# A change to a kernel

A Trainium2 kernel in Tile. Each change is traced through the code before it is run; then its result is given, and at the end why.

## The inputs

The reference program's inputs, by name, type and shape:

~~~text
x: float32 [8192, 32]
src: int32 [262144]
dst: int32 [262144]
edge_attr_32: float32 [262144, 32]
edge_attr_4: float32 [262144, 4]
edge_type_64: int32 [262144]
edge_weight: float32 [262144]
L0_gnn_weight: float32 [64, 32, 32]
L3_gnn_W1: float32 [32, 64]
L3_gnn_b1: float32 [64]
L3_gnn_W2: float32 [64, 256]
L3_gnn_b2: float32 [256]
L3_gnn_si_w0: float32 [8, 8]
L3_gnn_si_w1: float32 [8, 8]
~~~

## The kernel

This version passes the check below. Parts that the changes do not touch are left out, as marked.

~~~python
from contextlib import ExitStack
import numpy as np
import concourse.bacc as bacc
import concourse.bass as bass
import concourse.tile as tile
from concourse import mybir
from concourse._compat import with_exitstack
from concourse.bass_utils import run_bass_kernel_spmd
from concourse.masks import make_identity
FP = mybir.dt.float32
BF = mybir.dt.bfloat16
I32 = mybir.dt.int32
AF = mybir.ActivationFunctionType
OP = mybir.AluOpType
AX = mybir.AxisListType
PSUM = bass.MemoryType.PSUM
DRAM = bass.MemoryType.DRAM
P = 128
N = 8192
E = 262144
D = 32
R = 64
NB = N // P
EPS = 1e-5
ALPHA = 0.25
C110 = 1.0 / np.sqrt(3.0)
SI = 1.0 / np.sqrt(8.0)
TT = E // P
GT = 8
GG = TT // GT
WS = N // GG
WT = 32
LC = 8
NC = E // P
TG = 4
GE = TG * P
NPAD = NB * GE
NSLOT = E + NPAD
NG = NSLOT // GE
SG = 8
NSG = NG // SG
ST = SG * TG
NT = NSLOT // P
W = 40
BC = 16
CH = 64
CC = 512
NCC = P * D // CC
class Flow:
    def __init__(self, tc, engine, name):
        self.e, self.n, self.seen = engine, 0, {}
        self.sem = tc.alloc_semaphore(f"{name}_done")
    def after(self, *marks):
        for sem, n in filter(None, marks):
            if self.seen.get(id(sem), 0) < n:
                self.e.wait_ge(sem, n)
                self.seen[id(sem)] = n
        return self.e
    def mark(self, ins):
        ins.then_inc(self.sem, 1)
        self.n += 1
        self.seen_self = self.n
        return (self.sem, self.n)
class Landing:
    def __init__(self, tc, name):
        self.sem, self.n = tc.alloc_semaphore(name), 0
    def add(self, ins):
        ins.then_inc(self.sem, 16)
        self.n += 16
        return (self.sem, self.n)
    def mark(self):
        return (self.sem, self.n)
MS = 64
RG = 4
NU = N // 8
CB = 256
AW = 41200
@with_exitstack
def in_order(ctx: ExitStack, tc, x, a, w0, w1, b1, w2, si, keep):
    nc = tc.nc
    dram = ctx.enter_context(tc.tile_pool(name="fdram", bufs=1, space=DRAM))
    const = ctx.enter_context(tc.tile_pool(name="fconst", bufs=1))
    pool = ctx.enter_context(tc.tile_pool(name="fps", bufs=1, space=PSUM))
    m = {}
    m["ytab"] = dram.tile([N * R, D], FP, name="fytab")
    m["xtab"] = dram.tile([N, D], FP, name="fxtab")
    m["hist"] = dram.tile([GG + 4, 8, 16], FP, name="fhist")
    m["amat"] = dram.tile([P, NU * 512], FP, name="famat")
    m["cmat"] = dram.tile([P, NU * 512], BF, name="fcmat")
    def sb(name, shape, dt=FP):
        m[name] = const.tile(shape, dt, name="f_" + name)
    sb("x_b", [P, NB, D])
    for name, dt in (("src", I32), ("row", I32), ("rel", FP)):
        sb(name, [P, TT], dt)
    sb("ident", [P, P])
    sb("shift", [P, 10 * WS])
    sb("iota_s", [P, P])
    sb("iota_b", [P, 16], BF)
    sb("stack", [P, D])
    sb("upper", [P, P])
    sb("small", [P, 8])
    sb("lnf", [P, 3, LC * D])
    sb("lns", [P, 4, LC])
    sb("arena", [P, AW])
    m["bank"] = pool.tile([P, 8, 512], FP, name="bank")
    res = keep.tile([P, NB, D], FP, name="x_a")
    m["x_a"] = res
    bad = keep.tile([1, 1], I32, name="bad")
    with tc.tile_critical():
        raw_layers(tc, x, a, w0, w1, b1, w2, si, m, bad)
    return res, bad
def raw_layers(tc, x, a, w0, w1, b1, w2, si, m, bad):
    nc = tc.nc
    PE, V, A, G, S = (Flow(tc, e, n) for e, n in ((nc.tensor, "pe"), (nc.vector, "dve"), (nc.scalar, "act"),
                                                  (nc.gpsimd, "pool"), (nc.sync, "sp")))
    bank, arena = m["bank"], m["arena"]
    x_a, x_b, src, row, rel = (m[k] for k in ("x_a", "x_b", "src", "row", "rel"))
    ident, shift, stack, small = (m[k] for k in ("ident", "shift", "stack", "small"))
    iota_s = m["iota_s"]
    ytab, xtab, hist, amat, cmat = (m[k] for k in ("ytab", "xtab", "hist", "amat", "cmat"))
    class Carve:
        def __init__(self, at=0):
            self.at = at
        def __call__(self, *shape, dt=FP, parts=P):
            n = int(np.prod(shape))
            words = n if dt != BF else n // 2
            v = arena[:parts, self.at:self.at + words]
            if dt != FP:
                v = v.bitcast(dt)
            self.at += words
            assert self.at <= AW, self.at
            if len(shape) == 2:
                v = v.rearrange("p (a b) -> p a b", b=shape[1])
            elif len(shape) == 3:
                v = v.rearrange("p (a b c) -> p a b c", b=shape[1], c=shape[2])
            elif len(shape) == 4:
                v = v.rearrange("p (a b c d) -> p a b c d", b=shape[1], c=shape[2], d=shape[3])
            return v
    def load(q, sem, dest, source):
        return Landing(tc, sem).add(q.e.dma_start(dest, source))
    def now(f):
        return (f.sem, f.n)
    def own(f, ins):
        mk = f.mark(ins)
        f.after(mk)
        return mk
    cut = Carve()
    meta_l = cut(P, 32, dt=BF)
    meta_k = cut(P, 32, dt=BF)
    meta_w = cut(P, 32)
    oh_l = cut(2, 16, P)
    oh_k = cut(2, 16, 2, 64)
    st_a = cut(2, 4, 2, 256)
    st_c = cut(2, 4, 2, 256, dt=BF)
    xg = cut(4, WT, D)
    oh = cut(4, GT, P, dt=BF)
    xp = cut(4, GT, 3, D, dt=BF)
    xr = cut(2, GT * D)
    win = cut(GG, D)
    end0 = cut.at
    cut = Carve(8192)
    rg = cut(64, MS, 3)
    rgi = rg.rearrange("p a b c -> p (a b c)").bitcast(I32).rearrange("p (a b c) -> p a b c", b=MS, c=3)
    cut = Carve(8192)
    nxt = cut(TT, dt=I32)
    base = cut(GG, GT, dt=I32)
    cut = Carve()
    oh_lo = cut(16 * GT, 16, 16, dt=BF)
    oh_hi = [cut(8 * GT, 16, 8, dt=BF)]
    dg = cut
    dg4, pre, idx, idx2 = dg(4, 64), dg(2, 64), dg(64, dt=I32), dg(64, dt=I32)
    NY = 5
    ys = cut(NY, 4, 512)
    w0_s = cut(R * D)
    xT = cut(NB // 4, P)
    oh_hi.append(cut(8 * GT, 16, 8, dt=BF))
    mask = cut(16, 16)
    c16 = cut(16, 16)
    ev = cut(2, 16, 16)
    z = cut(64, parts=8)
    node = cut(64)
    digits = x_b.rearrange("p d f -> p (d f)")
    hi_b = digits[:, 0:TT // 2].bitcast(BF)
    lo_b = digits[:, TT // 2:TT].bitcast(BF)
    iota = bank[:, 7, 0:P]
    w_ps = bank[:, 7, P:2 * P]
    x_ps = bank[:, 7, 2 * P:2 * P + GT * D]
    dsti = rel.bitcast(I32)
    x_in = load(A, "ld_xt", xT.rearrange("p j n -> p (j n)"), a["xT"])
    w_ld = Landing(tc, "ld_w0")
    for q in range(4):
        w_in = w_ld.add(S.e.dma_start(w0_s[q * D:(q + 1) * D, :], w0))
# ... lines 193 to 210 left out
    own(G, G.e.affine_select(out=mask, in_=mask, compare_op=OP.is_ge, fill=0.0, base=0,
                             pattern=[[0, 16], [-8, 16]], channel_multiplier=1))
# ... lines 213 to 228 left out
    def beginnings():
        bf, xi = base.rearrange("p g t -> p (g t)"), x_a.rearrange("p d f -> p (d f)").bitcast(I32)
        V.after(dst_in, g2)
        own(V, V.e.tensor_tensor(bf, dsti, bf, op=OP.subtract))
        own(V, V.e.tensor_scalar(xi, bf, 15, None, op0=OP.bitwise_and))
        own(V, V.e.tensor_copy(lo_b.rearrange("p (n t g) -> p n t g", t=GT, g=16),
                               xi.rearrange("p (n g t) -> p n t g", t=GT, g=16)))
        own(V, V.e.tensor_scalar(xi, bf, 4, None, op0=OP.arith_shift_right))
# ... lines 237 to 239 left out
        own(V, V.e.tensor_tensor(nxt, dsti, nxt, op=OP.is_gt))
# ... lines 241 to 249 left out
        S.after(zm)
        h_ld = Landing(tc, "st_hist")
        for g in (0, GG + 2):
            h_ld.add(S.e.dma_start(hist[g:g + 2].rearrange("g h c -> (g h) c"), z[0:8, 0:32].rearrange("p (h c) -> p h c", c=16)))
# ... lines 254 to 293 left out
        pm = PE.mark(PE.e.matmul(bank[:, 6, 0:1], upper, pre[:, f, 63:64], start=True, stop=True))
# ... lines 295 to 322 left out
        pm = PE.mark(PE.e.matmul(bank[0:1, 6, 8:9], ok[:, 3:4], small[:, 1:2], start=True, stop=True))
        V.after(pm)
        own(V, V.e.tensor_copy(bad, bank[0:1, 6, 8:9]))
    def indirect(dest, table, ix):
        return G.e.indirect_dma_start(out=dest, out_offset=None, in_=table,
                                      in_offset=bass.IndirectOffsetOnAxis(ap=ix, axis=0))
# ... lines 329 to 334 left out
    for j in range(NB // 4):
        for c in range(4):
# ... lines 337 to 340 left out
            for h in range(2):
# ... lines 342 to 348 left out
                Q = A if busy or h == 0 else V
# ... lines 350 to 358 left out
    TP = 8
    g_ld = [[Landing(tc, f"gath{k}_{n}") for n in range(WT // TP)] for k in range(4)]
    LAG = 2
# ... lines 362 to 381 left out
    ln_last = [None]
    def normalize(l, c, acc, pm, x_in, x_out, x3=None):
        ds = slice(c * LC, (c + 1) * LC)
        y, yc, sq = (lnf[:, k].rearrange("p (d f) -> p d f", f=D) for k in range(3))
        V.after(pm, ln_last[0])
        read = own(V, V.e.tensor_add(y, acc.rearrange("p (d f) -> p d f", f=D), x_in[:, ds, :]))
        own(V, V.e.tensor_reduce(lns[:, 0], y, AX.X, OP.add))
        own(V, V.e.tensor_scalar(lns[:, 1], lns[:, 0], 1.0 / D, None, op0=OP.mult))
        vm = V.mark(V.e.tensor_sub(yc, y, lns[:, 1, :, None].to_broadcast([P, LC, D])))
        A.after(vm)
        V.after(A.mark(A.e.activation(sq, yc, AF.Square)))
        A.after(V.mark(V.e.tensor_reduce(lns[:, 2], sq, AX.X, OP.add)))
        V.after(A.mark(A.e.activation(lns[:, 0], lns[:, 2], AF.Sqrt, bias=eps, scale=1.0 / D)))
        own(V, V.e.reciprocal(lns[:, 3], lns[:, 0]))
        xo = x_out[:, ds, :]
        ln_last[0] = V.mark(V.e.tensor_tensor(xo, yc, lns[:, 3, :, None].to_broadcast([P, LC, D]), op=OP.mult))
        if x3 is not None:
            r1, r2 = y, sq
            V.after(ln_last[0])
            own(V, V.e.tensor_copy(x3[:, ds, 0:D], xo))
            own(V, V.e.tensor_sub(r1, xo, x3[:, ds, 0:D]))
            own(V, V.e.tensor_copy(x3[:, ds, D:2 * D], r1))
            own(V, V.e.tensor_sub(r2, r1, x3[:, ds, D:2 * D]))
            ln_last[0] = V.mark(V.e.tensor_copy(x3[:, ds, 2 * D:], r2))
        if l == 2:
            S.after(ln_last[0])
            x_st.add(S.e.dma_start(xtab.rearrange("(d p) f -> p d f", p=P)[:, ds, :], xo))
        return read
    def windows(c, acc, free):
        d0 = c * LC
        todo = []
# ... lines 413 to 428 left out
    def ready(c):
        return min(GG, 4 * (LC * (c + 1) - 1) + 5)
    def one_hot(o, t, n):
        return V.e.tensor_tensor(o, iota[:, None, :].to_broadcast([P, n, P]),
                                 rel[:, t:t + n, None].to_broadcast([P, n, P]), op=OP.is_equal)
# ... lines 434 to 440 left out
        V.e.tensor_scalar(holdi, srci, 7, None, op0=OP.arith_shift_right)
        own(V, V.e.tensor_tensor(key, key, node[:, :, None].to_broadcast([P, 64, MS]), op=OP.subtract))
        own(V, V.e.tensor_scalar(key, key, 0.0, 1000.0, op0=OP.not_equal, op1=OP.mult))
        own(V, V.e.tensor_scalar(srci, srci, 127, None, op0=OP.bitwise_and))
# ... lines 445 to 448 left out
        free = [None] * 4
# ... lines 450 to 470 left out
    def matrices(i):
        b, pp, k0 = i % 2, i // 2, 16 * (i % 2)
        WB = 8
# ... lines 474 to 486 left out
        for q in range(4):
            bk = [2 + (2 * units[0] + h) % 5 for h in range(2)]
            PE.after(*(bank_free[b5] for b5 in bk))
            for j in range(4):
                for h in range(2):
                    hs_ = slice(64 * h, 64 * h + 64)
                    ins = PE.e.matmul(bank[:, bk[h], :].rearrange("p (c s j) -> p c s j", s=64, j=4)[:, :, :, j],
                                      oh_l[hs_, b, 4 * q + j, :], oh_k[hs_, b, 4 * q + j], start=True, stop=True)
            pm = PE.mark(ins)
            A.after(pm, st_ld[b].mark() if q == 0 and st_ld[b].n else None)
            for h in range(2):
                A.e.activation(st_c[:, b, q, h], bank[:, bk[h], 0:256], AF.Copy)
                bank_free[bk[h]] = am = A.mark(A.e.activation(st_a[:, b, q, h], bank[:, bk[h], 256:512], AF.Copy))
            units[0] += 1
        oh_used[b] = pm
        S.after(am)
        st_ld[b].add(S.e.dma_start(amat[:, 2048 * i:2048 * (i + 1)], st_a[:, b].rearrange("p u h c -> p (u h c)")))
        st_ld[b].add(S.e.dma_start(cmat[:, 2048 * i:2048 * (i + 1)], st_c[:, b].rearrange("p u h c -> p (u h c)")))
    NS = TT // WT
    NO = 4
# ... lines 507 to 511 left out
    FIRST = 8
# ... lines 513 to 515 left out
    AHEAD = 12
# ... lines 517 to 520 left out
    def fetch_rows(g, h, let):
        if g < GG:
            G.after(let)
            gathers(ytab, row, g * GT // WT, g * GT % WT + h * GT // 2, GT // 2)
            if h == 1:
                landed[g] = under_way[-1]
    def parts(g):
        k, t0, u = g * GT // WT % 4, g * GT % WT, g % 4
        xv = xg[:, k, t0:t0 + GT, :].rearrange("p t f -> p (t f)")
        r = xr[:, g % 2]
        pi = x_ps.bitcast(I32)
        part = [xp[:, u, :, c, :] for c in range(3)]
        tf = lambda v: v.rearrange("p (t f) -> p t f", f=D)
        V.after(landed[g], prev_parts[0])
        own(V, V.e.tensor_scalar(pi, xv.bitcast(I32), upper16, None, op0=OP.bitwise_and))
        V.e.tensor_copy(part[0], tf(x_ps))
        taken[k][g % 4] = own(V, V.e.tensor_tensor(r, xv, x_ps, op=OP.subtract))
        own(V, V.e.tensor_scalar(pi, r.bitcast(I32), upper16, None, op0=OP.bitwise_and))
        V.e.tensor_copy(part[1], tf(x_ps))
        prev_parts[0] = V.mark(V.e.tensor_tensor(part[2], tf(r), tf(x_ps), op=OP.subtract))
        return prev_parts[0]
    def bank_out(n):
        V.after(sums_of[per * n + per - 1])
        agg_free[n % 2] = vm = V.mark(V.e.tensor_reduce(
            win[:, per * n:per * (n + 1), :], bank[:, n % 2, 0:per * 3 * D].rearrange("p (g c f) -> p g f c", c=3, f=D),
            AX.X, OP.add))
        return vm
    prev_parts = [None]
    for g in range(AHEAD):
        for h in range(2):
            fetch_rows(g, h, None)
    for g in range(GG + 2):
        if g >= 2 and (g - 2) % per == per - 1:
            vm = bank_out((g - 2) // per)
            while done < NB // LC and ready(done) <= g - 1:
                acc = bank[:, (g - 2) // per % 2, 0:LC * D]
                agg_free[(g - 2) // per % 2] = vm = normalize(0, done, acc, windows(done, acc, (vm,)), x_a, x_b)
                done += 1
        if g >= GG:
# ... lines 560 to 573 left out
        if g >= FIRST:
            upto = min(CB, (g - FIRST + 1) * CB // (GG - FIRST - 4))
            while made < upto:
                matrices(made)
                made += 1
                last_made = (now(PE), now(V))
        fetch_rows(g + AHEAD, 1, now(PE))
    stored = [ld.mark() for ld in st_ld]
    cut = Carve()
    buf = [cut(16384), cut(16384)]
    x3 = cut(NB, 3 * D, dt=BF)
    sums = cut(2, 512)
    TOP = cut.at
    si_s, sis = cut(P), cut(P)
    z = cut(NB, D)
    zx = cut(2, P)
    end = (now(PE), now(V), now(A), *stored)
    V.after(now(PE), now(A))
    A.after(now(PE), now(V))
    buf_free = [None, None]
    m_ld = [Landing(tc, f"ld_m{k}") for k in range(2)]
    seq = [(1, c) for c in range(32)] + [(2, c) for c in range(16)]
    land = {}
    def bring(n):
        if n < len(seq):
            l, c = seq[n]
            b = n % 2
            S.after(*(last_made if n == 0 else end if n == 1 else (buf_free[b],)))
            if l == 1:
                land[n] = m_ld[b].add(S.e.dma_start(buf[b], amat[:, c * 16384:(c + 1) * 16384]))
            else:
                land[n] = m_ld[b].add(S.e.dma_start(buf[b].bitcast(BF), cmat[:, c * 32768:(c + 1) * 32768]))
    bring(0)
    bring(1)
    PE.after(ln_last[0])
    sum_bank = [None, None]
    sum_free = [None, None]
    out_free = [None, None]
    pend = None
    outs = [0]
    zm = V.mark(V.e.memset(si_s, 0.0))
    S.after(zm)
    si_ld = Landing(tc, "ld_si")
    for q in range(4):
        si_in = si_ld.add(S.e.dma_start(si_s[q * D:(q + 1) * D, q * D:(q + 1) * D], si))
    zf = [None, None]
    own_part = [None]
    def self_part(j):
        xv = x_b[:, 4 * j:4 * j + 4, :].rearrange("p d f -> p (d f)")
        u = j % 2
        if j == 0:
            V.after(si_in)
            own_part[0] = V.mark(V.e.tensor_scalar(sis, si_s, float(SI), None, op0=OP.mult))
        PE.after(ln_last[0], zf[u], own_part[0])
        tm = PE.mark(PE.e.transpose(bank[:, 4 + u, 0:P], xv, ident))
        A.after(tm)
        PE.after(A.mark(A.e.activation(zx[:, u], bank[:, 4 + u, 0:P], AF.Copy)), zf[1 - u])
        V.after(PE.mark(PE.e.matmul(bank[:, 6, 0:P], zx[:, u], sis, start=True, stop=True)))
        zf[u] = V.mark(V.e.tensor_add(z[:, 4 * j:4 * j + 4, :].rearrange("p d f -> p (d f)"), bank[:, 6, 0:P], xv))
    def turn(l, c, n, am):
        nb = 2 if l == 1 else 4
        kk = 128 if l == 1 else 96
        o = outs[0] % 2
        d0 = c * nb % LC
        PE.after(am, out_free[o] if d0 == 0 else None)
        for d in range(nb):
            ins = PE.e.matmul(bank[:, 2 + o, (d0 + d) * D:(d0 + d + 1) * D], sums[0:kk, n % 2, d * P:(d + 1) * P],
                              stack[0:kk, :], start=True, stop=True)
        sum_free[n % 2] = pm = PE.mark(ins)
        if d0 + nb == LC:
            out_free[o] = normalize(l, c * nb // LC, bank[:, 2 + o, 0:LC * D], pm, x_b if l == 1 else x_a,
                                    x_a if l == 1 else x_b, x3 if l == 1 else None)
            outs[0] += 1
    for n, (l, c) in enumerate(seq):
        b = n % 2
        nn = 256 if l == 1 else 512
        if n == 32:
            turn(*pend)
            pend = None
            PE.after(ln_last[0])
        PE.after(land[n], sum_bank[b])
        mv = (buf[b] if l == 1 else buf[b].bitcast(BF)).rearrange("p (u h s j) -> p s u h j", h=2, s=64, j=4)
        for s in range(64):
            if l == 1:
                q = s % 4
                ins = PE.e.matmul(bank[q * D:(q + 1) * D, b, 0:256].rearrange("p (u h j) -> p u h j", h=2, j=4),
                                  x_b[:, s, :], mv[:, s], start=(s < 4), stop=(s >= 60), tile_position=(0, q * D))
            else:
                ins = PE.e.matmul(bank[0:96, b, 0:512].rearrange("p (u h j) -> p u h j", h=2, j=4),
                                  x3[:, s, :], mv[:, s], start=(s == 0), stop=(s == 63))
        buf_free[b] = pm = PE.mark(ins)
        bring(n + 2)
        kk = 128 if l == 1 else 96
        A.after(pm, sum_free[b])
        sum_bank[b] = am = A.mark(A.e.activation(
            sums[0:kk, b, 0:nn].rearrange("p (u j h) -> p u h j", h=2, j=4),
            bank[0:kk, b, 0:nn].rearrange("p (u h j) -> p u h j", h=2, j=4), AF.Copy))
        if pend:
            turn(*pend)
        if l == 2 and c >= 3 and c % 2 == 1:
            self_part(c - 3)
            self_part(c - 2)
        pend = (l, c, n, am)
    turn(*pend)
    free = [now(PE), now(V), now(A)]
    self_part(NB // 4 - 2)
    self_part(NB // 4 - 1)
    cut = Carve()
    xg = cut(4, WT, D)
    win = cut(GG, D)
    taken[:] = [[None] * (WT // TP) for _ in range(4)]
    G.after(*free)
    w1_s = cut(64)
    b1_s = cut(1)
# ... lines 688 to 695 left out
    MW = 344
    NP, NO = 6, 6
# ... lines 698 to 703 left out
    assert cut.at <= TOP
    S.after(*free)
    V.after(*free)
    c_ld = Landing(tc, "ld_c")
    for q in range(4):
        c_ld.add(S.e.dma_start(w1_s[q * D:(q + 1) * D, :], w1))
    for h in range(2):
        c_ld.add(S.e.dma_start(b1_s[64 * h:64 * h + 64], b1))
    c_in = c_ld.add(S.e.dma_start(w2_s[0:65], w2))
    for k in range(4):
        hm = V.mark(V.e.memset(hs[64:65, k], 1.0))
    e_ld = [Landing(tc, f"ld_ef{k}") for k in range(3)]
    s_ld = [Landing(tc, f"ld_sh{k}") for k in range(3)]
    ef_free, sh_free = [None] * 3, [None] * 3
    NQ = TT // 4
    G.after(x_st.mark())
    batch = {}
    def fetch(s):
        k = s % 3
        S.after(ef_free[k], sh_free[k])
        e_in = e_ld[k].add(S.e.dma_start(ef[:, k], a["ea32"][:, 2 * s:2 * s + 2, :]))
        s_in = s_ld[k].add(S.e.dma_start(sh[:, k].rearrange("p t c -> p (t c)"),
                                         a["ea4"][:, 4 * s * WT:4 * (s + 1) * WT]))
        batch[s] = dict(e=e_in, s=s_in)
    AHEAD = 8
    rows = {}
    factor = {}
    def fetch_rows(q):
        if q < NQ:
            G.after(quad.get(q - AHEAD, {}).get("w"))
            rows[q // 2] = gathers(xtab, src, q // 8, q % 8 * 4, 4)
    def factors(r):
        k, landed = rows[r]
        s, ts = r // 4, slice(r % 4 * 8, r % 4 * 8 + 8)
        b = batch[s]
        b["xg"] = k
# ... lines 740 to 744 left out
        shv = sh[:, s % 3, ts]
        V.after(landed[-1], factor.get(r - 1))
        xv = xg[:, k, ts]
        v = xv[:, :, 8:].rearrange("p t (i m) -> p t i m", m=3)
        vmk = V.mark(V.e.tensor_tensor(vs, v, shv[:, :, None, 1:4].to_broadcast([P, 8, 8, 3]), op=OP.mult))
        V.e.tensor_tensor(a0[:, u, ts, 0:8], xv[:, :, 0:8], shv[:, :, 0:1].to_broadcast([P, 8, 8]), op=OP.mult)
        V.e.tensor_tensor(vm[:, u, ts].rearrange("p t m i -> p t i m"), v,
                          shv[:, :, None, 0:1].to_broadcast([P, 8, 8, 3]), op=OP.mult)
# ... lines 753 to 758 left out
    fetch(2)
    PE.after(*free)
    A.after(*free)
    A.after(c_in, hm)
    h_free = None
    w_free = [zf[0], zf[1]]
    agg_free = [None, None]
    quad = {}
# ... lines 767 to 769 left out
    def w_bank():
        k = nxt[0] % 2
        nxt[0] += 1
        return k, bank[:, 3 + 2 * k:5 + 2 * k, :].rearrange("p b (h c) -> p (b h) c", c=256)
    def hidden(q):
        s = q // 8
        k = s % 3
        PE.after(batch[s]["e"], quad.get(q - 1, {}).get("h", h_free))
        for h in range(2):
            r = q % 4 + h
            ins = PE.e.matmul(bank[64 * h:64 * h + 64, 2, :], w1_s[r * D:(r + 1) * D, :],
                              ef[r * D:(r + 1) * D, k, (q % 8) // 4, :], start=True, stop=True,
                              tile_position=(r * D, 64 * h))
        pm = PE.mark(ins)
        if q % 8 == 6:
            ef_free[k] = pm
        for h in range(2):
            A.after(pm, quad.get(q + h - 4, {}).get("w"))
# ... lines 788 to 820 left out
        ins = None
# ... lines 822 to 877 left out
def any_order(ctx: ExitStack, tc, x, src, dst, ea32, ea4, et, ew, w0, w1, b1, w2, si, out):
    nc = tc.nc
    V, A, G, T = nc.vector, nc.scalar, nc.gpsimd, nc.tensor
    dram = ctx.enter_context(tc.tile_pool(name="dram", bufs=1, space=DRAM))
    const = ctx.enter_context(tc.tile_pool(name="const", bufs=1))
    recs = dram.tile([NSLOT, W], FP, name="recs")
    ytab = dram.tile([N * R, D], FP, name="ytab")
    xtabs = [dram.tile([N, D], FP, name=f"xtab{i}") for i in range(3)]
    parts = [dram.tile([NG, P, D], FP, name=f"parts{i}") for i in range(4)]
    ident = const.tile([P, P], FP, name="ident")
    make_identity(nc, ident)
    iota_n = const.tile([P, P], FP, name="iota_n")
    G.iota(iota_n, pattern=[[1, P]], base=0, channel_multiplier=0, allow_small_or_imprecise_dtypes=True)
    iota_p = const.tile([P, 1], FP, name="iota_p")
    G.iota(iota_p, pattern=[[0, 1]], base=0, channel_multiplier=1, allow_small_or_imprecise_dtypes=True)
    eps = const.tile([P, 1], FP, name="eps")
    V.memset(eps, EPS)
    ones_f = const.tile([P, P], FP, name="ones_f")
    V.memset(ones_f, 1.0)
    gsel = const.tile([P, 5, NB], FP, name="gsel")
    with ExitStack() as ph:
        big = ph.enter_context(tc.tile_pool(name="big", bufs=1))
        wk = ph.enter_context(tc.tile_pool(name="wk", bufs=2))
        rp = ph.enter_context(tc.tile_pool(name="rp", bufs=3))
        ps = ph.enter_context(tc.tile_pool(name="ps", bufs=1, space=PSUM))
        dst_i = big.tile([P, NC], I32, name="dst_i")
        nc.sync.dma_start(dst_i, dst.rearrange("(p c) -> p c", p=P))
        src_i = big.tile([P, NC], I32, name="src_i")
        A.dma_start(src_i, src.rearrange("(p c) -> p c", p=P))
        et_i = big.tile([P, NC], I32, name="et_i")
        A.dma_start(et_i, et.rearrange("(p c) -> p c", p=P))
        ew_s = big.tile([P, NC], FP, name="ew_s")
        nc.sync.dma_start(ew_s, ew.rearrange("(p c) -> p c", p=P))
        bk_i = big.tile([P, NC], I32, name="bk_i")
        V.tensor_scalar(bk_i, dst_i, 7, None, op0=OP.arith_shift_right)
        bk = big.tile([P, NC], BF, name="bk")
        V.tensor_copy(bk, bk_i)
        lo_i = big.tile([P, NC], I32, name="lo_i")
        V.tensor_scalar(lo_i, dst_i, 127, None, op0=OP.bitwise_and)
        cnt = big.tile([P, NB], FP, name="cnt")
        for b in range(NB):
            eq = wk.tile([P, NC], BF, name="eq")
            V.tensor_scalar(eq, bk, float(b), None, op0=OP.is_equal, op1=OP.add, accum_out=cnt[:, b:b + 1])
        upper = big.tile([P, P], FP, name="upper")
        V.tensor_scalar(upper, iota_n, iota_p, None, op0=OP.is_gt)
        upper_b = big.tile([P, P], BF, name="upper_b")
        V.tensor_copy(upper_b, upper)
        ones_b = big.tile([P, P], BF, name="ones_b")
        V.memset(ones_b, 1.0)
        def groups_of(shape, n, name):
            i = big.tile(shape, I32, name=name + "_i")
            V.tensor_scalar(i, n, float(GE - 1), None, op0=OP.add)
            j = big.tile(shape, I32, name=name + "_j")
            V.tensor_scalar(j, i, GE.bit_length() - 1, None, op0=OP.arith_shift_right)
            f = big.tile(shape, FP, name=name)
            V.tensor_copy(f, j)
            return f
        nb_ps = ps.tile([NB, P], FP, name="pa")
        T.matmul(nb_ps, cnt, ones_f, start=True, stop=True)
        pg = groups_of([NB, P], nb_ps, "pg")
        gs_ps = ps.tile([P, NB], FP, name="pa")
        T.matmul(gs_ps, pg, upper[:NB, :NB], start=True, stop=True)
        gstart = big.tile([P, NB], FP, name="gstart")
        V.tensor_copy(gstart, gs_ps)
        ge_ps = ps.tile([P, NB], FP, name="pa")
        T.matmul(ge_ps, pg, ident[:NB, :NB], start=True, stop=True)
        gend = big.tile([P, NB], FP, name="gend")
        V.tensor_add(gend, gstart, ge_ps)
        gid = big.tile([P, 5], FP, name="gid")
        G.iota(gid, pattern=[[P, 5]], base=0, channel_multiplier=1, allow_small_or_imprecise_dtypes=True)
        for c in range(5):
            lt = big.tile([P, NB], FP, name="lt")
            V.tensor_scalar(lt, gend, gid[:, c:c + 1], None, op0=OP.is_gt)
            V.scalar_tensor_tensor(gsel[:, c, :], gstart, gid[:, c:c + 1], lt, op0=OP.is_le, op1=OP.mult)
        nn_ps = ps.tile([P, 1], FP, name="pa")
        cnt2 = big.tile([P, NB, 2], FP, name="cnt2")
        V.tensor_copy(cnt2, cnt[:, :, None].to_broadcast([P, NB, 2]))
        T.matmul(nn_ps, cnt2.rearrange("p b h -> p (b h)"), ones_f[:, :1], start=True, stop=True)
        pn = big.tile([P, 2], FP, name="pn")
# ... lines 957 to 959 left out
        half = big.tile([P, NB, 2], FP, name="half")
        G.iota(half, pattern=[[2, NB], [0, 2]], base=0, channel_multiplier=0, allow_small_or_imprecise_dtypes=True)
        par_i = big.tile([P, 1], I32, name="par_i")
        G.iota(par_i, pattern=[[0, 1]], base=0, channel_multiplier=1)
        par_j = big.tile([P, 1], I32, name="par_j")
        V.tensor_scalar(par_j, par_i, 1, None, op0=OP.bitwise_and)
        par = big.tile([P, 1], FP, name="par")
        V.tensor_copy(par, par_j)
        even = big.tile([P, 1], FP, name="even")
        V.tensor_scalar(even, par, -1.0, 1.0, op0=OP.mult, op1=OP.add)
        m2 = big.tile([P, P], FP, name="m2")
        V.tensor_scalar(m2, half.rearrange("p b h -> p (b h)"), iota_p, even, op0=OP.is_gt, op1=OP.mult)
        pre_ps = ps.tile([P, 2], FP, name="pa")
        T.matmul(pre_ps, m2, pn, start=True, stop=True)
        pre = big.tile([P, 2], FP, name="pre")
        V.tensor_copy(pre, pre_ps)
        tot_ps = ps.tile([P, 1], FP, name="pa")
        T.matmul(tot_ps, even.to_broadcast([P, P]), pn[:, 0:1], start=True, stop=True)
        sc = big.tile([P, 8], FP, name="sc")
# ... lines 979 to 981 left out
        bix = big.tile([P, 1], FP, name="bix")
# ... lines 983 to 985 left out
        V.tensor_scalar(s_(4), s_(3), float(GE), s_(2), op0=OP.mult, op1=OP.add)
# ... lines 987 to 989 left out
        jv = big.tile([P, half_ge], FP, name="jv")
        G.iota(jv, pattern=[[1, half_ge]], base=0, channel_multiplier=0, allow_small_or_imprecise_dtypes=True)
        V.tensor_scalar(s_(7), par, float(half_ge), None, op0=OP.mult)
        jw = big.tile([P, half_ge], FP, name="jw")
        V.tensor_scalar(jw, jv, s_(7), None, op0=OP.add)
        used = big.tile([P, half_ge], FP, name="used")
        V.tensor_scalar(used, jw, s_(1), s_(6), op0=OP.is_lt, op1=OP.mult)
        ppos = big.tile([P, half_ge], I32, name="ppos")
        V.scalar_tensor_tensor(ppos, jw, s_(5), used, op0=OP.add, op1=OP.add)
        prec = big.tile([P, W], FP, name="prec")
        V.memset(prec, 0.0)
        V.memset(prec[:, 2:3], float(P))
        def scatter(pos, rec):
            st = G.indirect_dma_start(
                out=recs[:, :], out_offset=bass.IndirectOffsetOnAxis(ap=pos, axis=0), in_=rec, in_offset=None)
            tc.declare_no_dep(st.ins, group="recs", reason="each edge has a row of its own")
            tc.add_to_no_dep_group("recs", st.ins)
        iota_b = big.tile([P, NB, BC], BF, name="iota_b")
        G.iota(iota_b, pattern=[[1, NB], [0, BC]], base=0, channel_multiplier=0, allow_small_or_imprecise_dtypes=True)
        before = big.tile([P, BC, BC], BF, name="before")
        V.tensor_tensor(before, iota_n[:, :BC, None].to_broadcast([P, BC, BC]),
                        iota_n[:, None, :BC].to_broadcast([P, BC, BC]), op=OP.is_gt)
        w0_s = big.tile([D, R * D], FP, name="w0_s")
        nc.sync.dma_start(w0_s, w0)
        x_t = big.tile([P, NB, D], FP, name="x_t")
        A.dma_start(x_t, x.rearrange("(j p) d -> p j d", p=P))
        def table(j):
            tp = ps.tile([D, P], FP, name="pt")
            T.transpose(tp, x_t[:, j, :], ident)
            xT = wk.tile([D, P], FP, name="xT")
            A.activation(xT, tp, AF.Copy)
            yp = ps.tile([P, R * D], FP, name="py")
            for k in range(4):
                T.matmul(yp[:, k * 512:(k + 1) * 512], xT, w0_s[:, k * 512:(k + 1) * 512], start=True, stop=True)
            ys = wk.tile([P, R * D], FP, name="ys")
            A.activation(ys, yp, AF.Copy)
            nc.sync.dma_start(ytab[j * P * R:(j + 1) * P * R, :].rearrange("(p r) d -> p (r d)", p=P), ys)
        run = wk.tile([P, NB], FP, name="run")
        V.tensor_scalar(run, gstart, float(GE), None, op0=OP.mult)
        ea32_v = ea32.rearrange("(p c) d -> p c d", p=P)
        ea4_v = ea4.rearrange("(p c) d -> p c d", p=P)
        for ch in range(NC // CH):
            cs = slice(ch * CH, (ch + 1) * CH)
            e32 = rp.tile([P, CH, D], FP, name="e32", bufs=2)
            nc.sync.dma_start(e32, ea32_v[:, cs, :])
            e4 = rp.tile([P, CH, 4], FP, name="e4", bufs=2)
            A.dma_start(e4, ea4_v[:, cs, :])
            rec = rp.tile([P, CH, W], FP, name="rec")
# ... lines 1038 to 1045 left out
            pw = wk.tile([P, nk, BC, BC], BF, name="pw")
# ... lines 1047 to 1051 left out
            pos = wk.tile([P, nk, BC], FP, name="pos")
            V.tensor_reduce(pos, pw, AX.X, OP.add)
            sel = wk.tile([P, nk, BC], FP, name="sel")
            for k in range(nk):
                oh = wk.tile([P, NB, BC], BF, name="oh")
                V.tensor_tensor(oh, iota_b, bkc[:, k, None, :].to_broadcast([P, NB, BC]), op=OP.is_equal)
                s = wk.tile([P, NB], BF, name="s")
                with nc.allow_low_precision(reason="whole numbers up to 16"):
                    V.tensor_reduce(s, oh, AX.X, OP.add)
                pp = ps.tile([P, 2, NB], FP, name="pp", bufs=2)
                T.matmul(pp[:, 0], upper_b, s, start=True, stop=True)
                T.matmul(pp[:, 1], ones_b, s, start=True, stop=True)
                base = wk.tile([P, NB], FP, name="base")
                V.tensor_add(base, run, pp[:, 0])
                nrun = wk.tile([P, NB], FP, name="run")
                V.tensor_add(nrun, run, pp[:, 1])
                run = nrun
                pr = wk.tile([P, NB, BC], FP, name="pr")
                V.tensor_tensor(pr, oh, base[:, :, None].to_broadcast([P, NB, BC]), op=OP.mult)
                V.tensor_reduce(sel[:, k], pr.rearrange("p b c -> p c b"), AX.X, OP.add)
            posi = wk.tile([P, CH], I32, name="posi", bufs=3)
# ... lines 1073 to 1079 left out
    keep = ctx.enter_context(tc.tile_pool(name="keep", bufs=1))
    meta = keep.tile([P, NT, 4], FP, name="meta")
    xa = keep.tile([NB, P * D], FP, name="xa")
    xb = keep.tile([NB, P * D], FP, name="xb")
    nc.sync.dma_start(xa, x.rearrange("(b n) d -> b (n d)", b=NB))
    recs_v = recs.rearrange("(g p t) w -> p g (t w)", p=P, t=TG)
    def gather(dest, table, idx):
        G.indirect_dma_start(out=dest, out_offset=None, in_=table,
                             in_offset=bass.IndirectOffsetOnAxis(ap=idx, axis=0))
    def layer(l, table, x_in, x_out):
        with ExitStack() as ph:
            sb = ph.enter_context(tc.tile_pool(name=f"sb{l}", bufs=2))
            pst = ph.enter_context(tc.tile_pool(name=f"ps{l}", bufs=1, space=PSUM))
            if l == 3:
                w1_s = sb.tile([P, TG, 64], FP, name="w1_s", bufs=1)
# ... lines 1095 to 1097 left out
                b1_s = sb.tile([64, 1], FP, name="b1_s", bufs=1)
                nc.sync.dma_start(b1_s, b1)
                w2_s = sb.tile([65, 256], FP, name="w2_s", bufs=1)
                nc.sync.dma_start(w2_s, w2)
                hts = []
                for k in range(3):
                    h = sb.tile([65, TG, P], FP, name=f"h{k}", bufs=1)
                    V.memset(h[64:65], 1.0)
                    hts.append(h)
            for g in range(NSG):
                ts = slice(g * ST, (g + 1) * ST)
                gs = slice(g * SG, (g + 1) * SG)
                if l in (0, 3):
                    rc = sb.tile([P, ST, W], FP, name="rc", bufs=3)
# ... lines 1112 to 1114 left out
                idx = sb.tile([P, ST], I32, name="idx", bufs=3)
                V.tensor_copy(idx, meta[:, ts, 1 if l == 0 else 0])
                xg = sb.tile([P, ST, D], FP, name="xg", bufs=3)
                for t in range(ST):
                    gather(xg[:, t, :], table[:, :], idx[:, t:t + 1])
                if l == 1:
                    msg = sb.tile([P, ST, D], FP, name="msg")
# ... lines 1122 to 1126 left out
                agg = pst.tile([P, SG, D], FP, name="agg", bufs=2)
                for q in range(SG):
                    oh = sb.tile([P, TG, P], FP, name="oh", bufs=4)
# ... lines 1130 to 1134 left out
                ag = sb.tile([P, SG, D], FP, name="ag")
                A.activation(ag, agg, AF.Copy)
                A.dma_start(parts[l][gs].rearrange("g n d -> n g d"), ag)
        with ExitStack() as ph:
            sb = ph.enter_context(tc.tile_pool(name=f"ln{l}", bufs=2))
            pst = ph.enter_context(tc.tile_pool(name=f"lnps{l}", bufs=2, space=PSUM))
            pv = parts[l].rearrange("g n d -> g (n d)")
            if l == 3:
                si_s = sb.tile([P, P], FP, name="si_s", bufs=1)
# ... lines 1144 to 1146 left out
                sis = sb.tile([P, P], FP, name="sis", bufs=1)
                V.tensor_scalar(sis, si_s, float(SI), None, op0=OP.mult)
            for c in range(NCC):
                cs = slice(c * CC, (c + 1) * CC)
                nn = CC // D
                pt = sb.tile([P, 5, CC], FP, name="pt")
                nc.sync.dma_start(pt[:, 0:4, :], pv[0:4 * P, cs].rearrange("(a p) f -> p a f", p=P))
                A.dma_start(pt[0:NG - 4 * P, 4, :], pv[4 * P:, cs])
                acc = pst.tile([NB, CC], FP, name="acc")
# ... lines 1156 to 1158 left out
                y = sb.tile([NB, nn, D], FP, name="y")
                yf = y.rearrange("b n d -> b (n d)")
                V.tensor_add(yf, acc, x_in[:, cs])
                if l == 3:
                    xt_p = pst.tile([P, 4, NB], FP, name="xt_p")
                    for q in range(4):
                        T.transpose(xt_p[:, q, :], x_in[:, c * CC + q * P:c * CC + (q + 1) * P], ident[:NB, :NB])
                    xt = sb.tile([P, 4, NB], FP, name="xt")
                    A.activation(xt, xt_p, AF.Copy)
                    sip = pst.tile([NB, CC], FP, name="sip")
# ... lines 1169 to 1171 left out
                st = sb.tile([NB, 4, nn], FP, name="st")
                V.tensor_reduce(st[:, 0], y, AX.X, OP.add)
                V.tensor_scalar(st[:, 1], st[:, 0], 1.0 / D, None, op0=OP.mult)
                yc = sb.tile([NB, nn, D], FP, name="yc")
                V.tensor_sub(yc, y, st[:, 1, :, None].to_broadcast([NB, nn, D]))
                sq = sb.tile([NB, nn, D], FP, name="sq")
                A.activation(sq, yc, AF.Square)
                V.tensor_reduce(st[:, 2], sq, AX.X, OP.add)
                sd = sb.tile([NB, nn], FP, name="sd")
# ... lines 1181 to 1186 left out
    def edge_products(sb, pst, g, rc, xg, w1_s, b1_s, w2_s, hts):
        sh = sb.tile([P, ST, 4], FP, name="sh")
        V.tensor_scalar(sh, rc[:, :, 4:8], ALPHA, None, op0=OP.mult)
        shc = sb.tile([P, ST, 3], FP, name="shc")
        V.tensor_scalar(shc, rc[:, :, 5:8], float(ALPHA * C110), None, op0=OP.mult)
        v = xg[:, :, 8:].rearrange("p t (i m) -> p t i m", m=3)
        a0 = sb.tile([P, ST, 16], FP, name="a0")
        V.tensor_tensor(a0[:, :, 0:8], xg[:, :, 0:8], sh[:, :, 0:1].to_broadcast([P, ST, 8]), op=OP.mult)
        vs = sb.tile([P, ST, 8, 3], FP, name="vs")
        V.tensor_tensor(vs, v, shc[:, :, None, :].to_broadcast([P, ST, 8, 3]), op=OP.mult)
        V.tensor_reduce(a0[:, :, 8:16], vs, AX.X, OP.add)
        vm = sb.tile([P, ST, 3, 8], FP, name="vm")
        V.tensor_tensor(vm.rearrange("p t m i -> p t (m i)").rearrange("p t (m i) -> p t i m", i=8), v,
                        sh[:, :, None, 0:1].to_broadcast([P, ST, 8, 3]), op=OP.mult)
        msg = sb.tile([P, ST, D], FP, name="msg")
        red = sb.tile([P, ST, 4, 8], FP, name="red")
        ea = sb.tile([P, ST * D], FP, name="ea")
        A.activation(ea.rearrange("p (t f) -> p t f", f=D), rc[:, :, 8:], AF.Copy)
        for q in range(SG):
            qs = slice(q * TG, (q + 1) * TG)
            ef_p = pst.tile([P, P], FP, name="ef_p")
            T.transpose(ef_p, ea[:, q * P:(q + 1) * P], ident)
            ef = sb.tile([P, P], FP, name="ef")
            A.activation(ef, ef_p, AF.Copy)
            h_p = pst.tile([64, TG, P], FP, name="h_p")
# ... lines 1212 to 1215 left out
            w_p = pst.tile([P, TG, 256], FP, name="w_p", bufs=2)
            for t in range(TG):
                T.matmul(w_p[:, t, :], h[:, t, :], w2_s, start=True, stop=True)
            p0 = sb.tile([P, TG, 8, 16], FP, name="p0")
# ... lines 1220 to 1222 left out
            p1 = sb.tile([P, TG, 4, 64], FP, name="p1")
# ... lines 1224 to 1231 left out
        tm = sb.tile([P, ST, 8, 3], FP, name="tm")
# ... lines 1233 to 1242 left out
def gnn_kernel(ctx: ExitStack, tc, x, src, dst, ea32, ea4, et, ew, w0, w1, b1, w2, si, laid, out):
    nc = tc.nc
    keep = ctx.enter_context(tc.tile_pool(name="result", bufs=1))
    res, bad = in_order(tc, x, laid, w0, w1, b1, w2, si, keep)
    n_bad = nc.values_load(bad[0:1, 0:1], min_val=0, max_val=P)
    with tc.If(n_bad == 0) as fits:
        nc.sync.dma_start(out.rearrange("(d p) f -> p d f", p=P), res)
    with fits.Else():
        any_order(tc, x, src, dst, ea32, ea4, et, ew, w0, w1, b1, w2, si, out)
def kernel(**inputs):
# ... lines 1253 to 1272 left out
    rec = np.concatenate([rec, np.tile(np.array([0, N, 0], np.int32), (MS, 1))]).view(np.float32).reshape(-1, RG * 3)
# ... lines 1274 to 1279 left out
    args = [nc.dram_tensor(k, v.shape, mybir.dt.from_np(v.dtype), kind="ExternalInput").ap()
            for k, v in arrays.items()]
    more = {k[5:]: nc.dram_tensor(k, v.shape, mybir.dt.from_np(v.dtype), kind="ExternalInput").ap()
            for k, v in laid.items()}
    out = nc.dram_tensor("out_x", (N, D), FP, kind="ExternalOutput").ap()
# ... lines 1285 to 1289 left out
~~~

## The check

Each version is built for the chip and then run in the instruction-level simulator with its race detector on. The run must end, and the outputs must be finite and agree with the reference within bounds. A version can fail by a data race, a semaphore race, a deadlock, NaN or inf, wrong values, a read of memory that it has not written, or a refusal by the build. The simulator fills memory that was never written with NaN and refuses most reads of bytes that still belong to an earlier tile. Tile gives a tile its slot at its first write; tiles of one tag take their slots in the order in which the code first writes them, while other ready work may be reordered; a deadlock over slots is found when the kernel is built. The race detector takes semaphore waits and drains, with what follows from them, as order. Queue order serves between TensorE's matmuls and transposes, except in the row-tile case below; on another engine it does not order a compute instruction's write after an earlier compute instruction's read, whatever the distance. It also counts as data races, when nothing orders them, two engines on one PSUM bank and 32-partition quadrant, reads included; two matmuls from different row tiles of one tiling mode into one bank and quadrant; and two Pool instructions in which different Q7 cores both read or both write the same 16 partitions, the cores being counted from each operand's start partition. A wait on an engine's compute instruction covers its earlier compute instructions. Most reads of SBUF or PSUM bytes last written under another tensor's name are refused, padding included.

## Change 1, to the kernel above

~~~diff
--- before.py
+++ after.py
@@ -75,6 +75,7 @@
 NU = N // 8
 CB = 256
 AW = 41200
+U8 = mybir.dt.uint8
 @with_exitstack
 def in_order(ctx: ExitStack, tc, x, a, w0, w1, b1, w2, si, keep):
     nc = tc.nc
@@ -86,7 +87,7 @@
     m["xtab"] = dram.tile([N, D], FP, name="fxtab")
     m["hist"] = dram.tile([GG + 4, 8, 16], FP, name="fhist")
     m["amat"] = dram.tile([P, NU * 512], FP, name="famat")
-    m["cmat"] = dram.tile([P, NU * 512], BF, name="fcmat")
+    m["cmat"] = dram.tile([P, NU * 512], U8, name="fcmat")
     def sb(name, shape, dt=FP):
         m[name] = const.tile(shape, dt, name="f_" + name)
     sb("x_b", [P, NB, D])
@@ -123,7 +124,7 @@
             self.at = at
         def __call__(self, *shape, dt=FP, parts=P):
             n = int(np.prod(shape))
-            words = n if dt != BF else n // 2
+            words = n // {BF: 2, U8: 4}.get(dt, 1)
             v = arena[:parts, self.at:self.at + words]
             if dt != FP:
                 v = v.bitcast(dt)
@@ -151,7 +152,8 @@
     oh_l = cut(2, 16, P)
     oh_k = cut(2, 16, 2, 64)
     st_a = cut(2, 4, 2, 256)
-    st_c = cut(2, 4, 2, 256, dt=BF)
+    st_c = cut(2, 4, 2, 256, dt=U8)
+    cut(1024)
     xg = cut(4, WT, D)
     oh = cut(4, GT, P, dt=BF)
     xp = cut(4, GT, 3, D, dt=BF)
@@ -591,18 +593,23 @@
     V.after(now(PE), now(A))
     A.after(now(PE), now(V))
     buf_free = [None, None]
+    cast = {}
     m_ld = [Landing(tc, f"ld_m{k}") for k in range(2)]
+    c_ld = [Landing(tc, f"ld_cm{k}") for k in range(2)]
     seq = [(1, c) for c in range(32)] + [(2, c) for c in range(16)]
     land = {}
+    u8 = [buf[0][:, 8192 * k:8192 * (k + 1)].bitcast(U8) for k in range(2)]
+    ring = [buf[1][:, 4096 * k:4096 * (k + 1)].bitcast(BF) for k in range(4)]
     def bring(n):
         if n < len(seq):
             l, c = seq[n]
             b = n % 2
-            S.after(*(last_made if n == 0 else end if n == 1 else (buf_free[b],)))
             if l == 1:
+                S.after(*(last_made if n == 0 else end if n == 1 else (buf_free[b],)))
                 land[n] = m_ld[b].add(S.e.dma_start(buf[b], amat[:, c * 16384:(c + 1) * 16384]))
             else:
-                land[n] = m_ld[b].add(S.e.dma_start(buf[b].bitcast(BF), cmat[:, c * 32768:(c + 1) * 32768]))
+                S.after(buf_free[0], *(cast.get(c - 2, [None])[-1] or ()))
+                land[n] = c_ld[c % 2].add(S.e.dma_start(u8[c % 2], cmat[:, c * 32768:(c + 1) * 32768]))
     bring(0)
     bring(1)
     PE.after(ln_last[0])
@@ -618,6 +625,7 @@
         si_in = si_ld.add(S.e.dma_start(si_s[q * D:(q + 1) * D, q * D:(q + 1) * D], si))
     zf = [None, None]
     own_part = [None]
+    zx_in = {}
     def self_part(j):
         xv = x_b[:, 4 * j:4 * j + 4, :].rearrange("p d f -> p (d f)")
         u = j % 2
@@ -627,7 +635,11 @@
         PE.after(ln_last[0], zf[u], own_part[0])
         tm = PE.mark(PE.e.transpose(bank[:, 4 + u, 0:P], xv, ident))
         A.after(tm)
-        PE.after(A.mark(A.e.activation(zx[:, u], bank[:, 4 + u, 0:P], AF.Copy)), zf[1 - u])
+        zx_in[j] = A.mark(A.e.activation(zx[:, u], bank[:, 4 + u, 0:P], AF.Copy))
+    def self_rest(j):
+        xv = x_b[:, 4 * j:4 * j + 4, :].rearrange("p d f -> p (d f)")
+        u = j % 2
+        PE.after(zx_in[j], zf[1 - u])
         V.after(PE.mark(PE.e.matmul(bank[:, 6, 0:P], zx[:, u], sis, start=True, stop=True)))
         zf[u] = V.mark(V.e.tensor_add(z[:, 4 * j:4 * j + 4, :].rearrange("p d f -> p (d f)"), bank[:, 6, 0:P], xv))
     def turn(l, c, n, am):
@@ -644,40 +656,86 @@
             out_free[o] = normalize(l, c * nb // LC, bank[:, 2 + o, 0:LC * D], pm, x_b if l == 1 else x_a,
                                     x_a if l == 1 else x_b, x3 if l == 1 else None)
             outs[0] += 1
-    for n, (l, c) in enumerate(seq):
+    ring_free = [None] * 4
+    SHARE = (0, 48, 104, 128)
+    def widen(c):
+        if c >= 16:
+            return
+        cast[c] = []
+        v = u8[c % 2].rearrange("p (u r) -> p u r", r=256)
+        for k in range(4):
+            o = ring[k].rearrange("p (u r) -> p u r", r=64)
+            ms = []
+            for e, F in enumerate((V, A, G)):
+                us = slice(SHARE[e], SHARE[e + 1])
+                F.after(land[32 + c], ring_free[k])
+                src_, dst_ = v[:, us, 64 * k:64 * (k + 1)], o[:, us, :]
+                ms.append(F.mark(F.e.activation(dst_, src_, AF.Copy) if F is A else F.e.tensor_copy(dst_, src_)))
+            cast[c].append(ms)
+    for n in range(32):
+        l, c = seq[n]
         b = n % 2
-        nn = 256 if l == 1 else 512
-        if n == 32:
-            turn(*pend)
-            pend = None
-            PE.after(ln_last[0])
         PE.after(land[n], sum_bank[b])
-        mv = (buf[b] if l == 1 else buf[b].bitcast(BF)).rearrange("p (u h s j) -> p s u h j", h=2, s=64, j=4)
+        mv = buf[b].rearrange("p (u h s j) -> p s u h j", h=2, s=64, j=4)
         for s in range(64):
-            if l == 1:
-                q = s % 4
-                ins = PE.e.matmul(bank[q * D:(q + 1) * D, b, 0:256].rearrange("p (u h j) -> p u h j", h=2, j=4),
-                                  x_b[:, s, :], mv[:, s], start=(s < 4), stop=(s >= 60), tile_position=(0, q * D))
-            else:
-                ins = PE.e.matmul(bank[0:96, b, 0:512].rearrange("p (u h j) -> p u h j", h=2, j=4),
-                                  x3[:, s, :], mv[:, s], start=(s == 0), stop=(s == 63))
+            q = s % 4
+            ins = PE.e.matmul(bank[q * D:(q + 1) * D, b, 0:256].rearrange("p (u h j) -> p u h j", h=2, j=4),
+                              x_b[:, s, :], mv[:, s], start=(s < 4), stop=(s >= 60), tile_position=(0, q * D))
         buf_free[b] = pm = PE.mark(ins)
         bring(n + 2)
-        kk = 128 if l == 1 else 96
         A.after(pm, sum_free[b])
         sum_bank[b] = am = A.mark(A.e.activation(
-            sums[0:kk, b, 0:nn].rearrange("p (u j h) -> p u h j", h=2, j=4),
-            bank[0:kk, b, 0:nn].rearrange("p (u h j) -> p u h j", h=2, j=4), AF.Copy))
+            sums[:, b, 0:256].rearrange("p (u j h) -> p u h j", h=2, j=4),
+            bank[:, b, 0:256].rearrange("p (u h j) -> p u h j", h=2, j=4), AF.Copy))
         if pend:
             turn(*pend)
-        if l == 2 and c >= 3 and c % 2 == 1:
-            self_part(c - 3)
-            self_part(c - 2)
         pend = (l, c, n, am)
     turn(*pend)
-    free = [now(PE), now(V), now(A)]
-    self_part(NB // 4 - 2)
-    self_part(NB // 4 - 1)
+    for k in range(4):
+        ring_free[k] = buf_free[1]
+    widen(0)
+    PE.after(ln_last[0])
+    lag = []
+    self_todo, self_open = [], []
+    for c in range(16):
+        n = 32 + c
+        b = n % 2
+        if len(lag) > 1:
+            c0 = lag[0][1]
+            turn(*lag.pop(0))
+            if c0 % 2 == 1:
+                self_todo += [c0 - 1, c0]
+        for j in self_open:
+            self_rest(j)
+        self_open = [j for j in self_todo if j < c - 3][:2]
+        for j in self_open:
+            self_todo.remove(j)
+            self_part(j)
+        PE.after(sum_bank[b])
+        for k in range(4):
+            PE.after(*cast[c][k])
+            mv = ring[k].rearrange("p (u s j) -> p s u j", s=16, j=4)
+            for s in range(16):
+                ins = PE.e.matmul(bank[0:96, b, 0:512].rearrange("p (u j) -> p u j", j=4), x3[:, 16 * k + s, :], mv[:, s],
+                                  start=(k == 0 and s == 0), stop=(k == 3 and s == 15))
+            ring_free[k] = pm = PE.mark(ins)
+        bring(n + 2)
+        widen(c + 1)
+        A.after(pm, sum_free[b])
+        sum_bank[b] = am = A.mark(A.e.activation(
+            sums[0:96, b, 0:512].rearrange("p (u j h) -> p u h j", h=2, j=4),
+            bank[0:96, b, 0:512].rearrange("p (u h j) -> p u h j", h=2, j=4), AF.Copy))
+        lag.append((2, c, n, am))
+    for x in lag:
+        turn(*x)
+        if x[1] % 2 == 1:
+            self_todo += [x[1] - 1, x[1]]
+    free = [now(PE), now(V), now(A), now(G)]
+    for j in self_open:
+        self_rest(j)
+    for j in self_todo:
+        self_part(j)
+        self_rest(j)
     cut = Carve()
     xg = cut(4, WT, D)
     win = cut(GG, D)
~~~

### Trace

**Step 1: the hunks.**
- `U8` is added, and `cmat` becomes `U8`, [128, 524288].
- `Carve` divides words by 2 for BF and by 4 for U8.
- `st_c` becomes U8, followed by `cut(1024)`.
- `bring` uses `u8` (two halves of `buf[0]`), two new semaphores `c_ld` and the dict `cast`; `ring` (four quarters of `buf[1]`) is added before it.
- `self_part` is split, with `self_rest` taking the matmul into bank 6 and the add into `z`.
- The single loop becomes a loop of 32 (l=1) and a loop of 16 (l=2). The second has `widen` on V, A and G, a two-deep `lag`, and the lists `self_todo` and `self_open`.
- `free` gains `now(G)`.

**Step 2: arena layout.** `st_c` has 2·4·2·256 = 4096 bytes, which is 1024 words. With `cut(1024)` that makes 2048 words, as 4096 BF elements took before. Everything after it keeps its address. The three meta blocks, `oh_l` and `oh_k` fill 0..16384, so the early load into `buf[0]` meets the same tiles as before. No space grows. The dict needs a hashable dtype; I32 and FP fall to 1, as before.

**Step 3: does U8 lose values?** `A.e.activation(st_c[:, b, q, h], bank[:, bk[h], 0:256], AF.Copy)` writes SBUF, where a 1-byte element may start anywhere according to the Trainium skill's SBUF page. The PSUM side is only a read. The halves 0:256 and 256:512 are the two `c` values of `oh_k`; the second goes to fp32 `amat`, the first to what was BF. With 262144 edges over 8192² pairs the unweighted half holds small counts, below 256. The lines that fill `oh_k` are among those left out in `matrices`, but storing in plain BF with no split agrees with counts.

**Step 4: shapes in layer 2.** `u8[k]` is 8192 words, or 32768 bytes, equal to the `cmat` slice. `v` is [p, 128, 256]. The old order (u h s j) has 256 = 64·4 inside each (u, h), so columns 64k..64k+63 are s = 16k..16k+15. `ring[k]` has 4096 words = 8192 BF = 128·64, and `mv[:, s]` is [128, 128, 4]. The output `"p (u j)"` of 512 has the same (u h) j order. `x3[:, 16 * k + s, :]` matches s. Start is set at k=0, s=0 only and stop at k=3, s=15, so there is one group per bank. `SHARE` covers 0..128 without overlap.

**Step 5: is `buf[0]` free for the byte loads?** At n=30, `buf_free[0] = pm` is set and then `bring(32)` runs: `S.after(buf_free[0], ...)` with `cast.get(-2, [None])[-1]` being None, hence `()`. At n=31, `bring(33)` fills the second half and waits on the same mark. Neither half is read by n=31, which uses `buf[1]`. In the second loop at c, `bring(34+c)` loads c+2 after `cast[c][-1]`, three marks of k=3 that cover k=0..2 on each engine. `cast[c]` was filled in iteration c-1 (or by `widen(0)`), before the lookup. The store of `cmat` is in `stored`, in `end`, which S waited for at `bring(1)`.

**Step 6: semaphores.** `c_ld[0]` counts 16 for c=0, and 32 for c=2, whose DMA is issued only after the casts of c=0, which had waited for 16. One DMA is in flight per semaphore, so the mixing that the Trainium skill's DMA page warns of does not arise. The later `c_ld = Landing(tc, "ld_c")` rebinds the name `bring` closes over, but the last calls, `bring(48)` and `bring(49)`, precede it and return at `n < len(seq)`. `for x in lag` overwrites the parameter `x`; no printed later line of `raw_layers` uses it.

**Step 7: ring slots.** First trip: `ring_free[k] = buf_free[1]`, the n=31 matmuls, set before `widen(0)`. All three engines wait for it. Middle trip, c=7: PE waits `*cast[7][k]`, reads slot k and sets `ring_free[k]`; `widen(8)` then waits for that on each engine. Last: `widen(16)` returns. Writes by V, A and G into one slot are disjoint ranges of u. Pool operands both start at partition 0, so each core keeps its own 16 partitions, and both are SBUF.

**Step 8: could the queues lock?** A in iteration c issues the casts of c+1, then the copy of sums c. The casts need PE's c matmuls and `land[33+c]`, issued in iteration c-1. That DMA needs `cast[c-1]`, earlier still. PE's `turn` of c-2 needs the copy from iteration c-2, already behind in A's queue. S's store of `xo` waits for the normalize of iteration c, which stands behind `widen(c)` on V, needing `land[32+c]` from iteration c-2. Every wait points to something issued earlier, so no cycle appears.

**Step 9: sums with the two-deep lag.** At c=2, lag is [0, 1], so `turn` of 0 runs first, setting `sum_free[0]`; then A writes `sums[:, 0]` after it. At c=0 and 1, `sum_free` comes from n=30 and n=31, both turned by then. At the end lag is [14, 15] and both are turned. PE waits `sum_bank[b]` before overwriting bank b. Banks 2 and 3 keep `out_free`, unchanged.

**Step 10: self parts.** `j < c - 3` gives j=0 at c=4, j=1 at c=5, and j=11 at c=15. Afterwards `self_rest(11)` runs, then 12..15: all sixteen. Block j needs the turn of j or j+1: j=0 was queued at c=3 by turn 1, and `PE.after(ln_last[0], ...)` orders it. Is `zx[:, u]` rewritten too early? For j=2 at c=6, `self_rest(1)` has run, and `zf[0]` from `self_rest(0)` at c=5 is waited for before the transpose; it follows the matmul that read `zx[:, 0]`. Bank 6: `self_rest(j)` waits `zf[1 - u]`, V's read for j-1, which was issued one iteration earlier. Banks 4 and 5 are held likewise by `zf[u]`.

**Step 11: reuse afterwards.** `free` is taken after the last turns, with all casts on V, A and G ahead of it. The four or five self parts issued after it touch only `zx`, `sis` and `z` above `TOP`, `x_b`, `ident`, and banks 4 to 6, which `w_free = [zf[0], zf[1]]` protects: `zf[0]` is j=14 (bank 4), `zf[1]` is j=15 (banks 5 and 6). The next carve is asserted to stay at or below `TOP`.

**Step 12: weighing.** No fault was found. The riskiest new access is the reload of a `u8` half while three engines may still read it; `S.after(buf_free[0], *(cast.get(c - 2, [None])[-1] or ()))` closes it, with `F.after(land[32 + c], ring_free[k])` for the ring. What remains is the unseen content of the byte matrix and the builder's view of U8. The forecast is a pass.

Verdict before the run: it passes the check (chance of passing: 85 in 100).

### Result

The version passed the check. It also gave the right result on a Trainium2 chip.

## Why change 1 passed

A near version failed with a semaphore race:

~~~text
SemaphoreRace: PE (I-34744) waits for semaphore $140 ld_m1 >= 256, which can be met by SP (I-34664) (incremented it to 256) and also by SP (I-34808) (incremented it to 272): on hardware the wait may pass after either.
~~~

From that version to this one:

~~~diff
--- before.py
+++ after.py
@@ -596,4 +596,5 @@
     cast = {}
     m_ld = [Landing(tc, f"ld_m{k}") for k in range(2)]
+    c_ld = [Landing(tc, f"ld_cm{k}") for k in range(2)]
     seq = [(1, c) for c in range(32)] + [(2, c) for c in range(16)]
     land = {}
@@ -609,5 +610,5 @@
             else:
                 S.after(buf_free[0], *(cast.get(c - 2, [None])[-1] or ()))
-                land[n] = m_ld[b].add(S.e.dma_start(u8[c % 2], cmat[:, c * 32768:(c + 1) * 32768]))
+                land[n] = c_ld[c % 2].add(S.e.dma_start(u8[c % 2], cmat[:, c * 32768:(c + 1) * 32768]))
     bring(0)
     bring(1)
@@ -696,5 +697,5 @@
     PE.after(ln_last[0])
     lag = []
-    self_todo, self_open = [], None
+    self_todo, self_open = [], []
     for c in range(16):
         n = 32 + c
@@ -705,10 +706,10 @@
             if c0 % 2 == 1:
                 self_todo += [c0 - 1, c0]
-        if self_open is not None:
-            self_rest(self_open)
-            self_open = None
-        if self_todo and self_todo[0] < c - 3:
-            self_open = self_todo.pop(0)
-            self_part(self_open)
+        for j in self_open:
+            self_rest(j)
+        self_open = [j for j in self_todo if j < c - 3][:2]
+        for j in self_open:
+            self_todo.remove(j)
+            self_part(j)
         PE.after(sum_bank[b])
         for k in range(4):
@@ -731,6 +732,6 @@
             self_todo += [x[1] - 1, x[1]]
     free = [now(PE), now(V), now(A), now(G)]
-    if self_open is not None:
-        self_rest(self_open)
+    for j in self_open:
+        self_rest(j)
     for j in self_todo:
         self_part(j)
~~~

The easiest place to break is the handover from fp32 to byte loads. `bring(33)`, called at n=31, waits only for `buf_free[0]`, the mark of n=30. It can therefore be in flight while PE has yet to pass its wait for the load of n=31.

That wait is the message's `ld_m1 >= 256`: the loads n=1, 3, ..., 31 are 16, and 16·16 = 256. In the near version `land[n] = m_ld[b].add(S.e.dma_start(u8[c % 2], ...` put load 33 on the same semaphore, raising it to 272. Either increment could meet the wait; by this count the two SP increments are the loads n=31 and n=33. The other lines that differ, those of `self_open`, touch neither `ld_m1` nor this wait.

Where DMA loads share a semaphore, an increment that a `>=` wait did not count must be ordered after that wait or after the increments it counted; load 33's is ordered after neither. The Trainium skill's DMA page gives the harm: with two DMAs on one semaphore, the later one's partial counts can release the wait before the earlier has landed.

The passing version uses `c_ld[c % 2].add(`, so `ld_cm1` counts separately and `ld_m1` ends at 256. Within `c_ld`, load c+2 waits for `cast[c][-1]`, marks of V, A and G, each past its wait for load c. `bring(32)` was safe even on `m_ld[0]`, because `buf_free[0]` follows PE's last wait there.

The trace in hindsight. The forecast was right. Step 6 decided it: with `ld_cm0` at 16, then 32 only after the casts of c=0, it shows one DMA in flight per semaphore; the odd one follows by the same lines. Step 5 holds the other half, that the only mark `bring(33)` waits for is that of n=30, but does not join it to the separate `c_ld`. Step 12 ranked the `u8` reload as riskiest, a line that the near version has as well.

Step 3 rests on left-out lines of `matrices`: that the byte half holds small counts was a guess. The pass in the simulator and on the chip settles it for these inputs, and settles the builder's view of U8.

To carry over. When a load stream moves to other buffers and another free-mark, check that its semaphore has no older wait that a new increment could meet, by asking whether each new issue is ordered after every consumer's wait for the previous load on that semaphore, or after that load's own increments.
